# A change to a kernel

A Trainium2 kernel in raw Bass. Each change is traced through the code before it is run; then its result is given, and at the end why.

## The inputs

From the reference program:

~~~python
kernel_name = 'mk_cond_seq_d2_seqx_r4_29cc88'
~~~

The reference program's inputs, by name, type and shape:

~~~text
x: float32 [2, 1024, 288]
cond_1152: float32 [2, 288]
L0_cond_P: float32 [288, 64]
L0_cond_W: float32 [2016, 288]
L0_cond_b: float32 [2016]
L1_cond_qkv_w: float32 [288, 864]
L1_cond_qkv_b: float32 [864]
L1_cond_proj_w: float32 [288, 288]
L1_cond_proj_b: float32 [288]
L1_cond_fc1_w: float32 [288, 1152]
L1_cond_fc1_b: float32 [1152]
L1_cond_fc2_w: float32 [1152, 288]
L1_cond_fc2_b: float32 [288]
L1_cond_ada_w: float32 [288, 1728]
L1_cond_ada_b: float32 [1728]
~~~

## The kernel

This version passes the check below. Parts that the changes do not touch are left out, as marked.

~~~python
from contextlib import ExitStack
import concourse.bass as bass
from concourse import mybir
F32 = mybir.dt.float32
F16 = mybir.dt.float16
ALU = mybir.AluOpType
ACT = mybir.ActivationFunctionType
AX = mybir.AxisListType
B, T, D = 2, 1024, 288
R = 64
H, DH = 16, 18
MLP = 4 * D
P = 128
NT = B * T // P
CH = 512
NCH = B * T // CH
TPC = CH // P
# ... lines 18 to 25 stand in the diff
def build(nc, x, c, pmat, wskew, bskew, qkv_w, qkv_b, proj_w, proj_b, fc1_w, fc1_b, fc2_w, fc2_b, ada_w, ada_b, out):
    with ExitStack() as ctx:
        def sb(name, shape, dt=F32):
            return ctx.enter_context(nc.sbuf_tensor(name, shape, dt))
        def sem(name):
            return ctx.enter_context(nc.semaphore(name))
        psum = ctx.enter_context(nc.psum_tensor("psum", [P, 8, 512], F32))
        bank = [psum[:, i, :] for i in range(8)]
        X = sb("X", [P, NT, D])
# ... lines 35 to 54 stand in the diff
        ident = sb("ident", [P, P])
        ones = sb("ones", [P, P])
        scratch = sb("scratch", [P, 9320])
        used = [0]
        def part(rows, *dims):
            n = 1
            for d in dims:
                n *= d
            a = scratch[0:rows, used[0]:used[0] + n]
            used[0] += n
            if len(dims) == 2:
                a = a.rearrange("p (a b) -> p a b", a=dims[0])
            if len(dims) == 3:
# ... lines 68 to 80 stand in the diff
        SC = part(P, 4, 3, B)
        sc = SC[:, 3]
# ... lines 83 to 99 stand in the diff
        T1 = part(P, R)
        NTs = part(P, R)
        ST = sb("ST", [P, 2, 8, NT])
        MV = sb("MV", [P, 2, NT, 2])
        BN = sb("BN", [P, 2, 6])
        FOUR = sb("FOUR", [1, P], F16)
        SELV = sb("SELV", [P, DH], F16)
# ... lines 107 to 112 left out
        XN = scratch[:, o:o + 2 * TPC * DX].rearrange("p (a t n) -> p a t n", a=2, t=TPC)
# ... lines 114 to 116 left out
        HT = scratch[:, o:o + 5 * CH].bitcast(F16).rearrange("p (a s n) -> p a s n", a=2, s=5)
        o += 5 * CH
        QS = scratch[:, o:o + 4 * CH].bitcast(F16).rearrange("p (a s n) -> p a s n", a=4, s=2)
        assert o + 4 * CH <= 9320
        QKT = [big[:, 14336:22528].bitcast(F16).rearrange("p (w c) -> p w c", w=2),
               big[:, 0:8192].bitcast(F16).rearrange("p (w c) -> p w c", w=2)]
        VT = big[:, 8192:12288].bitcast(F16)
        E = big[:, 12288:12288 + 3 * CH].rearrange("p (a n) -> p a n", a=3)
        CST = big[:, 12288 + 3 * CH:14336].bitcast(F16)
        MASKQ, MASKK = CST[0:8, 0:CH], CST[0:9, CH:2 * CH]
        AO = stage[:, 0:NT * D].rearrange("p (b a e c d) -> p b a e c d", b=B, a=8, e=2, c=8)
        GT = [big[:, 0:NF * CH].bitcast(F16).rearrange("p (s f n) -> p s f n", s=2, f=NF),
# ... lines 129 to 149 stand in the diff
        delta_ready, x_rot = sem("delta_ready"), sem("x_rot")
        weights = sem("weights")
        mod_part = sem("mod_part")
        bn_s, stats, root2, scales = sem("bn_s"), sem("stats"), sem("root2"), sem("scales")
        ht_ones = sem("ht_ones")
        xn_ready, tr_ready, t32_ready, cast_done, split_done = (
            sem(n) for n in ("xn_ready", "tr_ready", "t32_ready", "cast_done", "split_done"))
        qk_ready, qk_high, qk_low = sem("qk_ready"), sem("qk_high"), sem("qk_low")
        qk_out = [sem(f"qk_out{i}") for i in range(4)]
        att_const = sem("att_const")
        att_rows = [sem(f"att_rows{i}") for i in range(2)]
        qk_in = [sem(f"qk_in{i}") for i in range(NCH)]
        v_in = [sem(f"v_in{i}") for i in range(NCH)]
        max_in = [sem(f"max_in{i}") for i in range(NCH)]
        mx_ready, mx_used, mx_half = sem("mx_ready"), sem("mx_used"), sem("mx_half")
        s_ready, exp_done = sem("s_ready"), sem("exp_done")
        vg_psum, vg_ready, pv_ready, o_sum, o_norm = (sem(n) for n in ("vg_psum", "vg_ready", "pv_ready", "o_sum", "o_norm"))
        proj_ready, proj_mul, x_mid = sem("proj_ready"), sem("proj_mul"), sem("x_mid")
        fc1_ready, gelu_sb, g_high, g_low = sem("fc1_ready"), sem("gelu_sb"), sem("g_high"), sem("g_low")
        fc2_ready, y_mul, y_ready = sem("fc2_ready"), sem("y_mul"), sem("y_ready")
# ... lines 170 to 194 stand in the diff
        FB = [bank[2], bank[3], bank[4]]
        YB = [bank[5], bank[6]]
        PARTS = ((0, 0, P), (1, 1, P), (2, 0, P), (3, 1, P), (0, 2, P), (1, 3, P), (4, 4, 98))
        MT = [(126 * m, min(126, 3 * D - 126 * m)) for m in range(7)]
# ... lines 199 to 204 left out
        MROWS = HALVES + 8
        LEAD = 22
        BEHIND = 2
        def operand(n, w, u, g, rows):
            r = R * (n % 2)
            return QKT[n // 2][r:r + rows, w, 4 * u + g:4 * u + g + 64 * P - 63:64]
        block = ctx.enter_context(nc.Block())
        @block.sync
        def _(sp):
            for b, (r0, n) in enumerate(BLK):
                sp.dma_start(PS[0:n, b, :], pmat[r0:r0 + n, :]).then_inc(in_p, 16)
# ... lines 216 to 239 stand in the diff
                    sp.wait_ge(qk_low, idx + 1)
                    sp.dma_start(qkd[:, n, f0:f0 + k, :].rearrange("c f n -> f c n"), QS[0:k, idx % 4, :, :]).then_inc(qk_out[idx % 4], 16)
                for j in range(4):
                    sp.wait_ge(qk_out[j], 16 * len(range(j, NQ * (n + 1), 4)))
            def rows_in(dst, r, n, half, w, s_):
                sp.dma_start(dst[r:r + DH, :].rearrange("p (h c) -> p h c", h=H),
                             qkd[half, n, D * w:D * w + D, :].rearrange("(h d) c -> d h c", h=H)).then_inc(s_, 16)
# ... lines 247 to 253 left out
            def const_rows(n):
                r = R * (n % 2) + HALVES
                for w, k, src in ((0, 8, MASKQ), (1, 9, MASKK)):
                    sp.dma_start(QKT[n // 2][r:r + k, w, :].rearrange("p (h c) -> p h c", h=H),
                                 src.unsqueeze(1).broadcast_to([k, H, CH])).then_inc(att_rows[n // 2], 16)
            def max_row(n):
                sp.wait_ge(mx_half, n + 1)
                r = R * (n % 2) + MROWS
                sp.dma_start(QKT[n // 2][r:r + 1, 0, :].rearrange("p (j u) -> p j u", j=P), MR[:, n, :]).then_inc(max_in[n], 16)
            sp.wait_ge(att_const, 1)
            sp.wait_ge(fill_done, NFILL)
            const_rows(0)
# ... lines 266 to 276 stand in the diff
            qk_rows(2)
            halves_out(3)
            qk_rows(3)
            max_row(0)
            sp.wait_ge(vg_psum, 4)
            v_rows(2)
            max_row(1)
            sp.wait_ge(vg_psum, 8)
            v_rows(3)
            max_row(2)
            max_row(3)
            for t in range(NT):
                sp.wait_ge(y_ready, t + 1)
# ... lines 290 to 296 stand in the diff
            def chain(ins):
                steps[0] += 1
                ins.then_inc(pool_step, 1)
                pool.wait_ge(pool_step, steps[0])
            pool.memset(CT[:, :, :], 0.0).then_inc(ct_clear, 1)
            chain(pool.memset(ident[:, :], 0.0))
            chain(pool.memset(below[:, :], -1.0))
            chain(pool.affine_select(out=ident[:, :], in_=ident[:, :], compare_op=ALU.not_equal, fill=1.0, base=0,
# ... lines 305 to 322 stand in the diff
            chain(pool.memset(lowrow[64:P, :], -1.0))
            chain(pool.affine_select(out=lowrow[96:P, :], in_=lowrow[96:P, :], compare_op=ALU.not_equal, fill=0.0, base=0,
                                     pattern=[[0, 1]], channel_multiplier=1))
            chain(pool.tensor_copy(SELV[:, :], ident[:, 0:DH]))
            for j in (DH, R, R + DH):
# ... lines 328 to 339 stand in the diff
                r = slice(0, 98)
                chain(pool.tensor_scalar(src[r, 2, :], src[r, 2, :], FINE, None, ALU.mult))
# ... lines 342 to 354 stand in the diff
                sel = pool.affine_select(out=dst.rearrange("p (m c) -> p m c", m=8), in_=dst.rearrange("p (m c) -> p m c", m=8),
                                         compare_op=keep, fill=0.0, base=0, pattern=[[-1, 8], [0, 64]], channel_multiplier=1)
                chain(sel) if dst is MASKQ else sel.then_inc(att_const, 1)
        @block.tensor
        def _(pe):
            pe.wait_ge(consts, 1)
            pe.wait_ge(in_p, 48)
# ... lines 362 to 453 stand in the diff
                    pe.wait_ge(g_new, k + 1)
                    if k >= 2:
# ... lines 456 to 477 stand in the diff
            mm.then_inc(rot_psum, 1)
# ... lines 479 to 491 stand in the diff
                if t >= 2:
                    pe.wait_ge(x_rot, t - 1)
                pe.matmul(FILL[t % 2][:, 0:D], ZT[:, P * t:P * t + P], ROT[:, t // 8, :], start=True, stop=True).then_inc(delta_ready, 1)
            def turn(n):
                pe.wait_ge(xn_ready, n + 1)
                for b, (r0, k) in enumerate(BLK):
# ... lines 498 to 500 left out
                    for j in range(TPC):
                        rows = 96 if b == 2 else P
                        mm = pe.transpose(f[0:rows, P * j:P * j + P], XN[:, n % 2, j, r0:r0 + rows], ident[:, :])
                    mm.then_inc(tr_ready, 1)
            def qkv(n):
# ... lines 506 to 508 left out
                for m, (f0, k) in enumerate(MT):
# ... lines 510 to 512 left out
                    for p_, (a_, w_, r) in enumerate(PARTS):
                        mm = pe.matmul(QB[idx % 2][0:k, :], WQ[0:r, w_, f0:f0 + k], HT[0:r, n % 2, a_, :], start=(p_ == 0), stop=(p_ == 6))
# ... lines 515 to 520 left out
            def maxima(s_):
# ... lines 522 to 527 left out
                for g in range(4):
                    mm = pe.matmul(MXB[s_ % 2][:, P * g:P * g + P], operand(n, 0, u, g, MROWS), operand(n, 1, u, g, MROWS),
# ... lines 530 to 577 left out
            def project(n):
# ... lines 579 to 581 left out
                for j in range(TPC):
# ... lines 583 to 585 left out
                    for p_, (a_, w_, r) in enumerate(PARTS):
                        mm = pe.matmul(QB[t % 2][:, 0:D], HT[0:r, n % 2, a_, P * j:P * j + P], WP[0:r, w_, :], start=(p_ == 0), stop=(p_ == 6))
# ... lines 588 to 593 left out
            def fc1(n):
# ... lines 595 to 597 left out
                for m in range(NF):
# ... lines 599 to 601 left out
                    for p_, (a_, w_, r) in enumerate(PARTS):
                        mm = pe.matmul(FB[idx % 3], W1[0:r, w_, P * m:P * m + P], HT[0:r, n % 2, a_, :], start=(p_ == 0), stop=(p_ == 6))
                    mm.then_inc(fc1_ready, 1)
            def fc2(n):
# ... lines 606 to 610 left out
                for j in range(TPC):
# ... lines 612 to 614 left out
                    cols = slice(P * j, P * j + P)
                    for half in range(2):
                        pe.matmul(YB[t % 2][:, 0:D], FOUR[:, :], B2[:, half, :], start=(half == 0), stop=False)
                    for f in range(NF):
                        for a_, w_ in ((0, 0), (1, 0), (0, 1)):
                            mm = pe.matmul(YB[t % 2][:, 0:D], g[:, a_, f, cols], W2[:, w_, f, :], start=False, stop=(f == NF - 1 and w_ == 1))
# ... lines 621 to 627 left out
                    fc2(n - 1)
            fc2(3 * NCH - 1)
        @block.scalar
# ... lines 631 to 691 stand in the diff
            def turn_out(n, l):
                for b in range(3):
                    idx = 3 * n + b
# ... lines 695 to 697 left out
                    rows = 96 if b == 2 else P
                    batch = (n % NCH) // 2
                    src, dst = TRB[idx % 2][0:rows, :], T32[0:rows, idx % 2, :]
                    if l == 0:
                        src = src.rearrange("p (a m v) -> p a m v", a=TPC, m=8)
                        dst = dst.rearrange("p (m a v) -> p a m v", a=TPC, m=8)
                    if l is None:
                        cp = act.mul(dst, src, FINE)
                    else:
                        cp = act.activation(dst, src, ACT.Identity,
                                            scale=MOD[0:rows, 2 * l + 1, b, batch:batch + 1], bias=MOD[0:rows, 2 * l, b, batch:batch + 1])
# ... lines 709 to 755 left out
        def _(dve):
            dve.wait_ge(gram, 1)
            dve.wait_ge(consts, 1)
            dve.tensor_copy(G[:, 0:R], MISC[0:R, 0:R]).then_inc(g_new, 1)
            dve.tensor_copy(A[:, :], PS[0:R, 0, :]).then_inc(a_new, 1)
            dve.wait_ge(g_new, 1)
            dve.wait_ge(a_new, 1)
            def silu_cond():
                dve.wait_ge(silu_e, 1)
                dve.tensor_scalar(SC[:, 1], SC[:, 0], 1.0, None, ALU.add).then_inc(silu_e, 1)
                dve.wait_ge(silu_e, 2)
# ... lines 767 to 819 stand in the diff
            def stat(l, t):
                idx = NT * l + t
                if t >= 2 or l:
                    dve.wait_ge(bn_s, 2 * idx - 2)
                dve.bn_stats(BN[:, t % 2, :], X[:, t, :]).then_inc(bn_s, 1)
# ... lines 825 to 987 left out
def kernel(**inputs):
# ... lines 989 to 994 left out
    for name in _INS:
        a = _np.ascontiguousarray(inputs[name])
        arrays[f"in_{name}_dram"] = a
        args.append(nc.dram_tensor(f"in_{name}_dram", a.shape, _mybir.dt.from_np(a.dtype), kind="ExternalInput").ap())
    args.append(nc.dram_tensor("out_0_dram", (2, 1024, 288), _mybir.dt.float32, kind="ExternalOutput").ap())
# ... lines 1000 to 1002 left out
~~~

## The check

Each version is built for the chip and then run in the instruction-level simulator with its race detector on. The run must end, and the outputs must be finite and agree with the reference within bounds. A version can fail by a data race, a semaphore race, a deadlock, NaN or inf, wrong values, a read of memory that it has not written, or a refusal by the build. The simulator fills memory that was never written with NaN and refuses most reads of bytes that still belong to an earlier tile.

## Change 1, to the kernel above

~~~diff
--- before.py
+++ after.py
@@ -18,8 +18,8 @@
 BLK = ((0, 128), (128, 128), (256, 32))
 NF = MLP // P
 NSKEW = R * (R - 1) // 2
-WROWS = 126
-WTILES = NSKEW // WROWS
+WTILES = 16
+WROWS = NSKEW // WTILES
 SQUARINGS = 16
 FINE = 64.0
 EPS = 1e-6
@@ -35,20 +35,24 @@
         big = sb("big", [P, 22528])
         WL = big[0:WROWS, 0:WTILES * D].rearrange("p (t n) -> p t n", t=WTILES)
         o = WTILES * D
-        WT = big[:, o:o + 3 * (NSKEW + 1)].rearrange("p (b n) -> p b n", b=3)
-        o += 3 * (NSKEW + 1)
         ADA = big[:, o:o + 18 * D].rearrange("p (b n) -> p b n", b=3)
+        o += 18 * D
+        SWP = big[:, o:o + 3 * D].rearrange("p (b n) -> p b n", b=3)
+        o += 3 * D
+        SW1 = big[:, o:o + 12 * D].rearrange("p (b n) -> p b n", b=3)
+        o += 12 * D
+        SCB = big[0:WROWS, o:o + 6 * D].rearrange("p (s b n) -> p s b n", s=3, b=B)
+        assert o + 6 * D <= 22528 - 3 * B * T
         XT = big[:, 22528 - 3 * B * T:22528].rearrange("p (b t) -> p b t", b=3)
         stage = sb("stage", [P, 18 * D])
         SWQ = stage[:, 0:9 * D].rearrange("p (b n) -> p b n", b=3)
         SW2 = stage[:, 9 * D:18 * D].rearrange("p (b n) -> p b n", b=NF)
-        SWP = big[:, 0:3 * D].rearrange("p (b n) -> p b n", b=3)
-        SW1 = big[:, 3 * D:15 * D].rearrange("p (b n) -> p b n", b=3)
+        CB = stage[0:WROWS, 9 * D:11 * D].rearrange("p (b n) -> p b n", b=B)
+        JUNK = stage[0:WROWS, 11 * D:15 * D].rearrange("p (a n) -> p a n", a=4)
         WQ = sb("WQ", [P, 5, 3 * D], F16)
         WP = sb("WP", [P, 5, D], F16)
         W1 = sb("W1", [P, 5, MLP], F16)
         W2 = sb("W2", [P, 2, NF, D], F16)
-        SB2 = big[0:1, 15 * D:16 * D]
         B2 = sb("B2", [1, 2, D], F16)
         GATE = sb("GATE", [P, 2, B, D])
         MOD = sb("MOD", [P, 4, 3, B])
@@ -68,13 +72,15 @@
                 a = a.rearrange("p (a b c) -> p a b c", a=dims[0], b=dims[1])
             return a
         ZT = part(R, B * T)
-        ROW = part(1, NSKEW + 1)
+        SB2 = part(1, D)
+        VR = part(WROWS, 2, B, WTILES)
+        BR = part(WROWS, WTILES)
         ADAB = part(1, 6 * D)
         ROT = part(R, B, D)
         below = part(R, R)
         lowrow = sb("lowrow", [P, 1])
         TWO = part(P, P)
-        MI = part(P, 3, P)
+        II = part(P, P)
         PS = part(P, 3, R)
         PT2 = part(P, D)
         CT = part(P, 3, B)
@@ -83,17 +89,16 @@
         G = part(R, 2 * R)
         A = part(R, R)
         RI = part(R, R)
-        HALF = part(R, R)
+        SG = part(R, R)
         RHO = part(R, R)
         ROWS = part(R, 4, R)
         CG = part(R, R)
         CA = part(R, R)
         RA = part(R, R)
-        TR = part(R, 2, R)
+        DJ = part(R, 2, R)
         dg = part(R, 8)
         V2 = part(P, R)
-        LT = part(R, B, R)
-        LM = part(R, B, R)
+        UP = part(R, B, R)
         NEGI = part(R, R)
         XX = part(P, 2 * R)
         YY = part(P, 2, 2 * R)
@@ -129,21 +134,25 @@
               big[:, NF * CH:2 * NF * CH].bitcast(F16).rearrange("p (s f n) -> p s f n", s=2, f=NF)]
         G32 = big[:, 2 * NF * CH:2 * NF * CH + 2 * CH].rearrange("p (a n) -> p a n", a=2)
         YT = big[:, 2 * (NF + 1) * CH:2 * (NF + 1) * CH + 6 * D].rearrange("p (a n) -> p a n", a=6)
+        vd = nc.dram_tensor("skew_entries", [B, NSKEW], F32, kind="Internal").ap()
         qkd = nc.dram_tensor("qkv_halves", [2, NCH, 3 * D, CH], F16, kind="Internal").ap()
-        in_p, in_c, in_w, in_row, in_ada, in_adab, in_wt = (sem(n) for n in ("in_p", "in_c", "in_w", "in_row", "in_ada", "in_adab", "in_wt"))
+        in_p, in_c, in_cb, in_w, in_br, in_ada, in_adab = (sem(n) for n in ("in_p", "in_c", "in_cb", "in_w", "in_br", "in_ada", "in_adab"))
+        in_wq, in_wp, in_w1, in_w2 = (sem(n) for n in ("in_wq", "in_wp", "in_w1", "in_w2"))
         in_x = [sem(f"in_x{i}") for i in range(NCH)]
         consts = sem("consts")
         pool_step = sem("pool_step")
         ct_clear = sem("ct_clear")
         silu_e = sem("silu_e")
         silu = sem("silu")
+        cb_e, cb_done = sem("cb_e"), sem("cb_done")
+        v_sum, v_all, v_out_done, up_clear, up_in = sem("v_sum"), sem("v_all"), sem("v_out_done"), sem("up_clear"), sem("up_in")
         gram = sem("gram")
         state0 = sem("state0")
         piv_row, piv_inv, gcoef, g_new = sem("piv_row"), sem("piv_inv"), sem("gcoef"), sem("g_new")
         rho_ready, row_ready = sem("rho_ready"), sem("row_ready")
-        a_row, a_sum, a_piv, acoef, a_new, a_sign = sem("a_row"), sem("a_sum"), sem("a_piv"), sem("acoef"), sem("a_new"), sem("a_sign")
+        a_row, a_piv, acoef, a_new, a_sign = sem("a_row"), sem("a_piv"), sem("acoef"), sem("a_new"), sem("a_sign")
         fill_ready, fill_done = sem("fill_ready"), sem("fill_done")
-        skew_raw, skew_sb, skew_low, skew_psum, skew_ready = sem("skew_raw"), sem("skew_sb"), sem("skew_low"), sem("skew_psum"), sem("skew_ready")
+        skew_psum, skew_ready = sem("skew_psum"), sem("skew_ready")
         exp_psum, exp_sb = sem("exp_psum"), sem("exp_sb")
         diag, root, basis = sem("diag"), sem("root"), sem("basis")
         rot_psum, rot_sb = sem("rot_psum"), sem("rot_sb")
@@ -170,25 +179,29 @@
         y_out = [sem(f"y_out{i}") for i in range(6)]
         xn_main = sem("xn_main")
         PIV = [bank[0], bank[1]]
-        AROW = bank[2]
+        AROW = [bank[2], bank[5]]
         FILL = [bank[3], bank[4]]
-        SKEW = bank[5]
         EXPM = bank[6]
         MISC = bank[7]
-        FPT, FW, FX, FZ, FG, FM = 0, 1, 13, 25, 29, 33
-        NFILL = 34
-        fill_step = {1: [0]}
-        for n in range(12):
-            fill_step.setdefault(2 + n, []).append(FW + n)
-            fill_step.setdefault(20 + n, []).append(FX + n)
-        for n in range(4):
-            fill_step.setdefault(36 + 4 * n, []).append(FZ + n)
-            fill_step.setdefault(53 + 2 * n, []).append(FG + n)
-        fill_step.setdefault(61, []).append(FM)
-        SKEW_AT = 15
-        EXP_AT = SKEW_AT + R // 4 + 1
-        NEXP = 4 + SQUARINGS
+        work = ["P'", (0, 0), (0, 1), (0, 2)]
+        for i in range(1, NCH):
+            work += [(i, 0), (i - 1, 3), (i, 1), (i, 2)]
+        work += ["mod", (NCH - 1, 3)]
+        FG = len(work)
+        NFILL = FG + 4
+        XDONE = [work.index((i, 2)) + 1 for i in range(NCH)]
+        pieces = []
+        for n, w in enumerate(work):
+            pieces += [(n, p_) for p_ in range(2 if w == "P'" else 12 if w == "mod" else 6 if w[1] == 3 else 4)]
+        last_piece = {n: i for i, (n, _) in enumerate(pieces)}
+        FIRST = 5
+        PER = 3
+        V_AT = 4
+        V_PER = 2
+        EXP_AT = 38
+        NEXP = 3 + SQUARINGS
         LAG = 2
+        assert FIRST + len(pieces) // PER < R + LAG
         TRB = [bank[0], bank[1]]
         QB = [bank[2], bank[3]]
         MXB, SB, VB, PO = [bank[0], bank[1]], [bank[2], bank[3]], bank[4], [bank[5], bank[6]]
@@ -216,24 +229,34 @@
             sp.wait_ge(ct_clear, 1)
             for b, (r0, n) in enumerate(BLK):
                 sp.dma_start(CT[0:n, b, :], c[:, r0:r0 + n].rearrange("b p -> p b"), allow_slow_non_contiguous=True).then_inc(in_c, 16)
-            sp.dma_start(WL, wskew.rearrange("(t p) n -> p t n", p=WROWS)).then_inc(in_w, 16)
-            sp.dma_start(ROW[:, 1:], bskew.rearrange("(a n) -> a n", a=1)).then_inc(in_row, 16)
+            sp.dma_start(CB, c.unsqueeze(0).broadcast_to([WROWS, B, D])).then_inc(in_cb, 16)
+            sp.dma_start(WL, wskew.rearrange("(p t) n -> p t n", p=WROWS)).then_inc(in_w, 16)
             for i in range(NCH):
                 b, a = divmod(TPC * i, 8)
                 sp.dma_start(X[:, TPC * i:TPC * i + TPC, :], x[b].rearrange("(p a) d -> p a d", a=8)[:, a:a + TPC, :]).then_inc(in_x[i], 16)
+            sp.dma_start(BR, bskew.rearrange("(p t) -> p t", p=WROWS)).then_inc(in_br, 16)
+            def staged(w, bias, dst, s_):
+                sp.dma_start(dst[:, 0:2, :], w[0:2 * P, :].rearrange("(b p) n -> p b n", p=P)).then_inc(s_, 16)
+                for g in range(3):
+                    sp.dma_start(dst[32 * g:32 * g + 32, 2, :], w[2 * P:D, :]).then_inc(s_, 16)
+                for g in range(2):
+                    sp.dma_start(dst[96 + g:97 + g, 2, :], bias.rearrange("(a n) -> a n", a=1)).then_inc(s_, 16)
+            staged(qkv_w, qkv_b, SWQ, in_wq)
             sp.dma_start(ADAB[:, :], ada_b.rearrange("(a n) -> a n", a=1)).then_inc(in_adab, 16)
             for b, (r0, n) in enumerate(BLK):
                 sp.dma_start(ADA[0:n, b, :], ada_w[r0:r0 + n, :]).then_inc(in_ada, 16)
-            for w, bias, dst in ((qkv_w, qkv_b, SWQ), (proj_w, proj_b, SWP), (fc1_w, fc1_b, SW1)):
-                if w is proj_w:
-                    sp.wait_ge(fill_done, FX)
-                sp.dma_start(dst[:, 0:2, :], w[0:2 * P, :].rearrange("(b p) n -> p b n", p=P)).then_inc(in_wt, 16)
-                for g in range(3):
-                    sp.dma_start(dst[32 * g:32 * g + 32, 2, :], w[2 * P:D, :]).then_inc(in_wt, 16)
-                for g in range(2):
-                    sp.dma_start(dst[96 + g:97 + g, 2, :], bias.rearrange("(a n) -> a n", a=1)).then_inc(in_wt, 16)
-            sp.dma_start(SW2, fc2_w.rearrange("(b p) n -> p b n", p=P)).then_inc(in_wt, 16)
-            sp.dma_start(SB2[:, :], fc2_b.rearrange("(a n) -> a n", a=1)).then_inc(in_wt, 16)
+            sp.wait_ge(v_all, 1)
+            sp.dma_start(vd.rearrange("b (p t) -> p b t", p=WROWS), VR[:, 1]).then_inc(v_out_done, 16)
+            sp.wait_ge(v_out_done, 16)
+            sp.wait_ge(up_clear, 1)
+            for i in range(R - 1):
+                at = i * (2 * R - 1 - i) // 2
+                sp.dma_start(UP[i:i + 1, :, i + 1:R], vd[:, at:at + R - 1 - i].unsqueeze(0),
+                             allow_slow_non_contiguous=True).then_inc(up_in, 16)
+            sp.dma_start(SW2, fc2_w.rearrange("(b p) n -> p b n", p=P)).then_inc(in_w2, 16)
+            sp.dma_start(SB2[:, :], fc2_b.rearrange("(a n) -> a n", a=1)).then_inc(in_w2, 16)
+            staged(proj_w, proj_b, SWP, in_wp)
+            staged(fc1_w, fc1_b, SW1, in_w1)
             def halves_out(n):
                 for m, (f0, k) in enumerate(MT):
                     idx = NQ * n + m
@@ -266,11 +289,11 @@
             const_rows(1)
             halves_out(0)
             qk_rows(0)
+            sp.wait_ge(weights, 8)
             v_rows(0)
             halves_out(1)
             qk_rows(1)
             v_rows(1)
-            sp.wait_ge(weights, 6)
             const_rows(2)
             const_rows(3)
             halves_out(2)
@@ -290,7 +313,6 @@
                 sp.dma_start(out[t // 8].rearrange("(p a) d -> p a d", a=8)[:, t % 8, :], YT[:, t % 6, :]).then_inc(y_out[t % 6], 16)
             for j in range(6):
                 sp.wait_ge(y_out[j], 16 * len(range(j, NT, 6)))
-        N_WT = 16 * (3 * 6 + 2)
         @block.gpsimd
         def _(pool):
             steps = [0]
@@ -305,18 +327,15 @@
                                      pattern=[[-1, P]], channel_multiplier=1))
             chain(pool.affine_select(out=below[:, :], in_=below[:, :], compare_op=ALU.is_gt, fill=0.0, base=0,
                                      pattern=[[-1, R]], channel_multiplier=1))
-            chain(pool.memset(WT[:, :, 0:1], 0.0))
-            chain(pool.memset(ROW[:, 0:1], 0.0))
             chain(pool.memset(ones[:, :], 1.0))
             pool.tensor_copy(G[:, R:2 * R], ident[0:R, 0:R]).then_inc(consts, 1)
             pool.wait_ge(consts, 1)
             chain(pool.tensor_scalar(TWO[:, :], ident[:, :], 2.0, None, ALU.mult))
             chain(pool.tensor_scalar(NEGI[:, :], ident[0:R, 0:R], -1.0, None, ALU.mult))
-            for m in range(3):
-                for g in range(2):
-                    for h in range(2):
-                        chain(pool.tensor_scalar(MI[R * g:R * g + R, m, R * h:R * h + R],
-                                                 ident[R * g:R * g + R, R * g:R * g + R], 4.0 - m, None, ALU.mult))
+            pool.memset(UP[:, :, :], 0.0).then_inc(up_clear, 1)
+            for g in range(2):
+                for h in range(2):
+                    chain(pool.tensor_copy(II[R * g:R * g + R, R * h:R * h + R], ident[R * g:R * g + R, R * g:R * g + R]))
             pool.memset(MOD[:, :, :, :], 0.0).then_inc(consts, 1)
             pool.wait_ge(consts, 2)
             chain(pool.memset(lowrow[:, :], 0.0))
@@ -328,12 +347,8 @@
                 chain(pool.tensor_tensor(SELV[:, :], SELV[:, :], ident[:, j:j + DH], ALU.add))
             chain(pool.memset(VG[:, :, :, DH:DH + 1], 1.0))
             chain(pool.memset(FOUR[:, :], FINE))
-            pool.wait_ge(skew_sb, 2)
-            for b in range(B):
-                pool.affine_select(out=LM[:, b, :], in_=LT[:, b, :], compare_op=ALU.is_gt, fill=0.0, base=0,
-                                   pattern=[[-1, R]], channel_multiplier=1).then_inc(skew_low, 1)
-            pool.wait_ge(in_wt, N_WT)
-            for src, dst, n in ((SWQ, WQ, 3 * D), (SWP, WP, D), (SW1, W1, MLP)):
+            for src, dst, n, s_ in ((SWQ, WQ, 3 * D, in_wq), (SWP, WP, D, in_wp), (SW1, W1, MLP, in_w1)):
+                pool.wait_ge(s_, 96)
                 chain(pool.tensor_scalar(src[:, 0:2, :], src[:, 0:2, :], FINE, None, ALU.mult))
                 chain(pool.tensor_copy(dst[:, 0:2, :], src[:, 0:2, :]))
                 pool.tensor_tensor(dst[:, 2:4, :], src[:, 0:2, :], dst[:, 0:2, :], ALU.subtract).then_inc(weights, 1)
@@ -342,13 +357,13 @@
                 chain(pool.tensor_copy(dst[r, 4, :], src[r, 2, :]))
                 chain(pool.tensor_scalar(dst[r, 4, :], dst[r, 4, :], lowrow[r, :], None, ALU.mult))
                 pool.tensor_tensor(dst[r, 4, :], src[r, 2, :], dst[r, 4, :], ALU.add).then_inc(weights, 1)
+            pool.wait_ge(in_w2, 32)
             chain(pool.tensor_scalar(SW2, SW2, FINE, None, ALU.mult))
             chain(pool.tensor_copy(W2[:, 0], SW2))
             pool.tensor_tensor(W2[:, 1], SW2, W2[:, 0], ALU.subtract).then_inc(weights, 1)
             chain(pool.tensor_scalar(SB2[:, :], SB2[:, :], FINE, None, ALU.mult))
             chain(pool.tensor_copy(B2[:, 0], SB2[:, :]))
             pool.tensor_tensor(B2[:, 1], SB2[:, :], B2[:, 0], ALU.subtract).then_inc(weights, 1)
-            pool.wait_ge(fill_done, NFILL)
             chain(pool.memset(MASKK, MROW))
             for dst, value, keep in ((MASKQ, MASK[0], ALU.is_equal), (MASKK[0:8], MASK[1], ALU.not_equal)):
                 chain(pool.memset(dst, value))
@@ -362,92 +377,68 @@
             for b, (r0, n) in enumerate(BLK):
                 mm = pe.matmul(MISC[0:R, 0:R], PS[0:n, b, :], PS[0:n, b, :], start=(b == 0), stop=(b == 2))
             mm.then_inc(gram, 1)
-            def filler(n):
-                if n >= 2:
+            def filler(n, p_):
+                f = FILL[n % 2]
+                if p_ == 0 and n >= 2:
                     pe.wait_ge(fill_done, n - 1)
-                f = FILL[n % 2]
-                if n == FPT:
-                    for g in range(2):
-                        for b, (r0, k) in enumerate(BLK):
-                            mm = pe.matmul(f[R * g:R * g + R, r0:r0 + k], PS[0:k, b, :], ident[0:k, 0:k], start=True, stop=True)
-                elif n < FX:
-                    q, b = divmod(n - FW, 3)
-                    if n == FW:
-                        pe.wait_ge(in_w, 16)
-                    r0, k = BLK[b]
-                    for j in range(4):
-                        mm = pe.transpose(f[0:k, WROWS * j:WROWS * j + WROWS], WL[:, 4 * q + j, r0:r0 + k], ident[0:WROWS, 0:WROWS])
-                elif n < FZ:
-                    i, b = divmod(n - FX, 3)
-                    if b == 0:
+                if work[n] == "P'":
+                    for b, (r0, k) in enumerate(BLK):
+                        mm = pe.matmul(f[R * p_:R * p_ + R, r0:r0 + k], PS[0:k, b, :], ident[0:k, 0:k], start=True, stop=True)
+                elif work[n] != "mod" and work[n][1] < 3:
+                    i, b = work[n]
+                    if b == 0 and p_ == 0:
                         pe.wait_ge(in_x[i], 16)
                     r0, k = BLK[b]
-                    for j in range(TPC):
-                        mm = pe.transpose(f[0:k, P * j:P * j + P], X[:, TPC * i + j, r0:r0 + k], ident[:, :])
-                elif n < FG:
-                    i = n - FZ
-                    pe.wait_ge(fill_done, FX + 3 * i + 3)
-                    for b, (r0, k) in enumerate(BLK):
-                        mm = pe.matmul(f[0:R, :], PS[0:k, b, :], XT[0:k, b, CH * i:CH * i + CH], start=(b == 0), stop=(b == 2))
-                elif n < FM:
-                    g, b = divmod(n - FG, 2)
-                    if n == FG:
+                    mm = pe.transpose(f[0:k, P * p_:P * p_ + P], X[:, TPC * i + p_, r0:r0 + k], ident[:, :])
+                elif work[n] != "mod":
+                    i = work[n][0]
+                    if p_ == 0:
+                        pe.wait_ge(fill_done, XDONE[i])
+                    half, b = divmod(p_, 3)
+                    r0, k = BLK[b]
+                    c0 = CH * i + CH // 2 * half
+                    mm = pe.matmul(f[0:R, CH // 2 * half:CH // 2 * (half + 1)], PS[0:k, b, :], XT[0:k, b, c0:c0 + CH // 2], start=(b == 0), stop=(b == 2))
+                else:
+                    if p_ == 0:
                         pe.wait_ge(in_ada, 48)
                         pe.wait_ge(in_adab, 16)
                         pe.wait_ge(silu, 1)
-                    cols = slice((2 + 3 * g) * D, (3 + 3 * g) * D)
+                    v, mb = divmod(p_, 3)
+                    c0, m = BLK[mb]
+                    o_ = f[0:m, (v * 3 + mb) * B:(v * 3 + mb) * B + B]
+                    c0 += (0, 1, 3, 4)[v] * D
                     for kb, (r0, k) in enumerate(BLK):
-                        pe.matmul(f[:, 0:D], sc[0:k, kb, b:b + 1].broadcast_to([k, P]), ADA[0:k, kb, cols], start=(kb == 0), stop=False)
-                    mm = pe.matmul(f[:, 0:D], ones[0:1, :], ADAB[:, cols], start=False, stop=True)
-                else:
-                    for v, vec in enumerate((0, 1, 3, 4)):
-                        for mb, (c0, m) in enumerate(BLK):
-                            for rep in range(3 if mb == 2 else 1):
-                                o_ = f[32 * rep:32 * rep + m, (v * 3 + mb) * B:(v * 3 + mb) * B + B]
-                                cols = slice(vec * D + c0, vec * D + c0 + m)
-                                for kb, (r0, k) in enumerate(BLK):
-                                    pe.matmul(o_, ADA[0:k, kb, cols], sc[0:k, kb, :], start=(kb == 0), stop=False)
-                                mm = pe.matmul(o_, ADAB[:, cols], ones[0:1, 0:B], start=False, stop=True)
-                mm.then_inc(fill_ready, 1)
-            def skew_rows(q):
-                if q == 0:
-                    pe.wait_ge(fill_done, FX)
-                    pe.wait_ge(silu, 1)
-                    pe.wait_ge(in_row, 16)
-                for i in range(4 * q, 4 * q + 4):
-                    at = i * (2 * R - 1 - i) // 2 - i
-                    o_ = SKEW[0:R, B * i:B * i + B]
-                    for kb, (r0, k) in enumerate(BLK):
-                        pe.matmul(o_, WT[0:k, kb, at:at + R], sc[0:k, kb, :], start=(kb == 0), stop=False)
-                    mm = pe.matmul(o_, ROW[:, at:at + R], ones[0:1, 0:B], start=False, stop=True)
-                if q == R // 4 - 1:
-                    mm.then_inc(skew_raw, 1)
+                        pe.matmul(o_, ADA[0:k, kb, c0:c0 + m], sc[0:k, kb, :], start=(kb == 0), stop=False)
+                    mm = pe.matmul(o_, ADAB[:, c0:c0 + m], ones[0:1, 0:B], start=False, stop=True)
+                if pieces[last_piece[n]] == (n, p_):
+                    mm.then_inc(fill_ready, 1)
+            def gate(n):
+                f = FILL[n % 2]
+                pe.wait_ge(fill_done, n - 1)
+                g, b = divmod(n - FG, 2)
+                cols = slice((2 + 3 * g) * D, (3 + 3 * g) * D)
+                for kb, (r0, k) in enumerate(BLK):
+                    pe.matmul(f[:, 0:D], sc[0:k, kb, b:b + 1].broadcast_to([k, P]), ADA[0:k, kb, cols], start=(kb == 0), stop=False)
+                pe.matmul(f[:, 0:D], ones[0:1, :], ADAB[:, cols], start=False, stop=True).then_inc(fill_ready, 1)
             def skew_matrix():
                 pe.wait_ge(consts, 2)
-                pe.wait_ge(skew_low, 2)
+                pe.wait_ge(up_in, 16 * (R - 1))
                 for b in range(B):
                     o_ = EXPM[R * b:R * b + R, 0:R]
-                    pe.matmul(o_, LM[:, b, :], ident[0:R, 0:R], start=True, stop=False)
-                    mm = pe.matmul(o_, NEGI[:, :], LM[:, b, :], start=False, stop=True)
+                    pe.matmul(o_, ident[0:R, 0:R], UP[:, b, :], start=True, stop=False)
+                    mm = pe.matmul(o_, UP[:, b, :], NEGI[:, :], start=False, stop=True)
                 mm.then_inc(skew_psum, 1)
             def exp_step(n):
                 if n == 0:
-                    pe.wait_ge(consts, 2)
                     pe.wait_ge(skew_ready, 2)
-                else:
-                    pe.wait_ge(exp_sb, n)
-                src = YY[:, (n + 1) % 2, :]
+                pe.wait_ge(exp_sb, n + 1)
+                src = YY[:, n % 2, :]
                 for b in range(B):
                     g = slice(R * b, R * b + R)
                     for h in range(2):
                         cols = slice(R * h, R * h + R)
-                        if n < 3:
-                            pe.matmul(EXPM[g, cols], ident[g, g], MI[g, n, cols], start=True, stop=False)
-                        elif n >= 4:
-                            pe.matmul(EXPM[g, cols], TWO[g, g], src[g, cols], start=True, stop=False)
-                        lhs = (XX if n < 4 else src)[g, R - R * h:2 * R - R * h]
-                        rhs = ident[g, g] if n == 0 else src[g, cols]
-                        mm = pe.matmul(EXPM[g, cols], lhs, rhs, start=(n == 3), stop=True)
+                        lhs = (XX if n < 3 else src)[g, R - R * h:2 * R - R * h]
+                        mm = pe.matmul(EXPM[g, cols], lhs, src[g, cols], start=True, stop=True)
                 mm.then_inc(exp_psum, 1)
             for k in range(R + LAG):
                 if k < R:
@@ -456,22 +447,28 @@
                         pe.wait_ge(row_ready, k - 1)
                     pe.matmul(PIV[k % 2][0:R, k:R + k + 1], ident[0:R, k:k + 1].broadcast_to([R, R]), G[:, k:R + k + 1],
                               start=True, stop=True).then_inc(piv_row, 1)
+                own = pieces[max(0, PER * (k - FIRST)):max(0, PER * (k - FIRST + 1))]
+                for n, p_ in own[:1]:
+                    filler(n, p_)
                 j = k - LAG
-                if j >= 0:
+                if 0 <= j < R - 1:
+                    one = ident[0:R, j:j + 1].broadcast_to([R, R])
+                    pe.wait_ge(row_ready, j + 1)
+                    pe.matmul(AROW[j % 2][0:R, j:R], one, ROWS[:, j % 4, j:R], start=True, stop=False)
                     pe.wait_ge(a_new, j + 1)
-                    pe.matmul(AROW[0:R, j:R], ident[0:R, j:j + 1].broadcast_to([R, R]), A[:, j:R],
-                              start=True, stop=True).then_inc(a_row, 1)
-                for n in fill_step.get(k, ()):
-                    filler(n)
-                if SKEW_AT <= k < SKEW_AT + R // 4:
-                    skew_rows(k - SKEW_AT)
+                    pe.matmul(AROW[j % 2][0:R, j:R], NEGI[:, j:j + 1].broadcast_to([R, R]), A[:, j:R], start=False, stop=False)
+                    pe.wait_ge(a_sign, j + 1)
+                    pe.matmul(AROW[j % 2][0:R, j:R], SG[:, j:j + 1].broadcast_to([R, R]), A[:, j:R],
+                              start=False, stop=True).then_inc(a_row, 1)
+                for n, p_ in own[1:]:
+                    filler(n, p_)
                 if k == EXP_AT:
                     skew_matrix()
                 if EXP_AT < k <= EXP_AT + NEXP:
                     exp_step(k - EXP_AT - 1)
             pe.wait_ge(basis, 2)
-            pe.wait_ge(exp_sb, NEXP)
-            last = YY[:, (NEXP + 1) % 2, :]
+            pe.wait_ge(exp_sb, NEXP + 1)
+            last = YY[:, NEXP % 2, :]
             for b in range(B):
                 g = slice(R * b, R * b + R)
                 mm = pe.matmul(EXPM[g, 0:R], last[g, R:2 * R], V2[g, :], start=True, stop=True)
@@ -479,13 +476,15 @@
             pe.wait_ge(rot_sb, 1)
             for b in range(B):
                 g = slice(R * b, R * b + R)
-                mm = pe.matmul(SKEW[g, 0:R], T1[g, :], V2[g, :], start=True, stop=True)
+                mm = pe.matmul(MISC[g, 0:R], T1[g, :], V2[g, :], start=True, stop=True)
             mm.then_inc(rot_psum, 1)
             pe.wait_ge(rot_sb, 2)
             for b in range(B):
                 g = slice(R * b, R * b + R)
                 mm = pe.matmul(PIV[b][0:R, 0:D], NTs[g, :], PT2[g, :], start=True, stop=True)
             mm.then_inc(rot_psum, 1)
+            for n in range(FG, NFILL):
+                gate(n)
             pe.wait_ge(rot_sb, 4)
             pe.wait_ge(fill_done, NFILL)
             for t in range(NT):
@@ -631,61 +630,55 @@
         def _(act):
             act.wait_ge(in_c, 48)
             act.activation(SC[:, 0], CT[:, :, :], ACT.Exp, scale=-1.0).then_inc(silu_e, 1)
+            act.wait_ge(in_cb, 16)
+            act.activation(SCB[:, 0], CB, ACT.Exp, scale=-1.0).then_inc(cb_e, 1)
+            act.wait_ge(cb_e, 1)
+            act.activation(SCB[:, 1], SCB[:, 0], ACT.Copy, bias=1.0).then_inc(cb_e, 1)
             def fill_out(n):
                 act.wait_ge(fill_ready, n + 1)
                 f = FILL[n % 2]
-                if n == FPT:
-                    cp = act.copy(PT2[:, :], f[:, 0:D])
-                elif n < FX:
-                    q, b = divmod(n - FW, 3)
-                    k = BLK[b][1]
-                    cp = act.copy(WT[0:k, b, 1 + 4 * WROWS * q:1 + 4 * WROWS * (q + 1)], f[0:k, 0:4 * WROWS])
-                elif n < FZ:
-                    i, b = divmod(n - FX, 3)
-                    k = BLK[b][1]
-                    cp = act.copy(XT[0:k, b, CH * i:CH * i + CH], f[0:k, :])
-                elif n < FG:
-                    i = n - FZ
-                    cp = act.copy(ZT[:, CH * i:CH * i + CH], f[0:R, :])
-                elif n < FM:
+                if n >= FG:
                     g, b = divmod(n - FG, 2)
                     cp = act.mul(GATE[:, g, b, :], f[:, 0:D], 1.0 / (FINE * FINE))
+                elif work[n] == "P'":
+                    cp = act.copy(PT2[:, :], f[:, 0:D])
+                elif work[n] != "mod":
+                    i, b = work[n]
+                    if b < 3:
+                        k = BLK[b][1]
+                        cp = act.copy(XT[0:k, b, CH * i:CH * i + CH], f[0:k, :])
+                    else:
+                        cp = act.copy(ZT[:, CH * i:CH * i + CH], f[0:R, :])
                 else:
                     act.wait_ge(consts, 2)
                     fv = f[:, 0:24].rearrange("p (v m b) -> p v m b", v=4, b=B)
-                    for v in range(4):
-                        for m, rows in ((slice(0, 2), P), (slice(2, 3), 96)):
-                            cp = act.activation(MOD[0:rows, v, m, :], fv[0:rows, v, m, :], ACT.Copy, scale=FINE,
-                                                bias=FINE if v % 2 else 0.0)
-                            if (v, rows) != (3, 96):
+                    for q in range(2):
+                        cp = act.activation(MOD[:, q:4:2, 0:2, :], fv[:, q:4:2, 0:2, :], ACT.Copy, scale=FINE, bias=FINE * q)
+                        for rep in range(3):
+                            cp = act.activation(MOD[32 * rep:32 * rep + 32, q:4:2, 2, :], fv[0:32, q:4:2, 2, :], ACT.Copy, scale=FINE, bias=FINE * q)
+                            if rep < 2 or q == 0:
                                 cp.then_inc(mod_part, 1)
                 cp.then_inc(fill_done, 1)
             for k in range(R + LAG + 1):
-                if k < R:
+                if k < R - 1:
                     act.wait_ge(piv_inv, k + 1)
-                    act.activation(RHO[:, k:k + 1], RI[:, k:k + 1], ACT.Sqrt, scale=4.0).then_inc(rho_ready, 1)
+                    act.activation(RHO[:, k:k + 1], RI[:, k:k + 1], ACT.Sqrt, scale=1.0).then_inc(rho_ready, 1)
                     act.wait_ge(rho_ready, k + 1)
                     act.wait_ge(g_new, k + 2)
                     if k >= 4:
                         act.wait_ge(a_new, k - 2)
                     act.activation(ROWS[:, k % 4, k:R], PIV[k % 2][0:R, k:R], ACT.Copy, scale=RHO[:, k:k + 1]).then_inc(row_ready, 1)
-                for n in fill_step.get(k - 1, ()):
-                    fill_out(n)
-                if k == SKEW_AT + R // 4:
-                    act.wait_ge(skew_raw, 1)
-                    sk = SKEW[0:R, 0:B * R].rearrange("p (i b) -> p b i", b=B)
-                    for b in range(B):
-                        act.copy(LT[:, b, :], sk[:, b, :]).then_inc(skew_sb, 1)
+                for n, i in last_piece.items():
+                    if FIRST + i // PER == k - 1:
+                        fill_out(n)
                 if k == EXP_AT + 1:
                     act.wait_ge(skew_psum, 1)
                     for h in range(2):
                         act.mul(XX[:, R * h:R * h + R], EXPM[:, 0:R], (1 - 2 * h) * 2.0 ** -SQUARINGS).then_inc(skew_ready, 1)
-                if EXP_AT + 1 < k <= EXP_AT + 1 + NEXP:
-                    n = k - EXP_AT - 2
-                    act.wait_ge(exp_psum, n + 1)
-                    act.mul(YY[:, n % 2, :], EXPM[:, 0:2 * R], 1.0 / (4 - n) if n < 3 else 1.0).then_inc(exp_sb, 1)
             act.wait_ge(diag, 2)
             act.activation(dg[:, 2:3], dg[:, 0:1], ACT.Sqrt, scale=1.0).then_inc(root, 1)
+            for n in range(FG, NFILL):
+                fill_out(n)
             def norm_root(l):
                 act.wait_ge(stats, l + 1)
                 act.activation(ST[:, l, 1, :], ST[:, l, 0, :], ACT.Sqrt).then_inc(root2, 1)
@@ -767,53 +760,93 @@
                 dve.reciprocal(SC[:, 2], SC[:, 1]).then_inc(silu_e, 1)
                 dve.wait_ge(silu_e, 3)
                 dve.tensor_tensor(SC[:, 3], SC[:, 2], CT[:, :, :], ALU.mult).then_inc(silu, 1)
+            def silu_rows():
+                dve.wait_ge(cb_e, 2)
+                dve.reciprocal(SCB[:, 2], SCB[:, 1]).then_inc(cb_e, 1)
+                dve.wait_ge(cb_e, 3)
+                dve.tensor_tensor(SCB[:, 2], SCB[:, 2], CB, ALU.mult).then_inc(cb_done, 1)
+            def skew_entries(t):
+                if t == 0:
+                    dve.wait_ge(in_w, 16)
+                    dve.wait_ge(cb_done, 1)
+                for b in range(B):
+                    n = B * t + b
+                    if n >= 4:
+                        dve.wait_ge(v_sum, n - 3)
+                    dve.tensor_tensor_reduce(JUNK[:, n % 4, :], WL[:, t, :], SCB[:, 2, b, :], 1.0, 0.0, ALU.mult, ALU.add,
+                                             VR[:, 0, b, t:t + 1]).then_inc(v_sum, 1)
+            def sign(j):
+                dve.scalar_tensor_tensor(out=SG[:, j:j + 1], in0=A[:, j:j + 1], scalar=0.0, in1=TWO[0:R, j:j + 1],
+                                         op0=ALU.is_ge, op1=ALU.mult).then_inc(a_sign, 1)
+            def exp_out(n):
+                dst = YY[:, (n + 1) % 2, :]
+                if n == -1:
+                    dve.wait_ge(skew_ready, 2)
+                    op = dve.scalar_tensor_tensor(out=dst, in0=XX[:, :], scalar=0.25, in1=II[:, :], op0=ALU.mult, op1=ALU.add)
+                else:
+                    dve.wait_ge(exp_psum, n + 1)
+                    if n < 2:
+                        op = dve.scalar_tensor_tensor(out=dst, in0=EXPM[:, 0:2 * R], scalar=1.0 / (3 - n), in1=II[:, :], op0=ALU.mult, op1=ALU.add)
+                    elif n == 2:
+                        op = dve.tensor_copy(dst, EXPM[:, 0:2 * R])
+                    else:
+                        dve.wait_ge(exp_sb, n + 1)
+                        op = dve.scalar_tensor_tensor(out=dst, in0=YY[:, n % 2, :], scalar=2.0, in1=EXPM[:, 0:2 * R], op0=ALU.mult, op1=ALU.add)
+                op.then_inc(exp_sb, 1)
+            dve.wait_ge(consts, 2)
+            sign(0)
             for k in range(R + LAG):
-                g, j = k < R, k - LAG
-                if g:
+                j = k - LAG
+                if k < R:
                     dve.wait_ge(piv_row, k + 1)
                     dve.reciprocal(RI[:, k:k + 1], PIV[k % 2][0:R, k:k + 1]).then_inc(piv_inv, 1)
-                if j >= 0:
-                    dve.wait_ge(a_row, j + 1)
-                    dve.tensor_scalar(HALF[:, j:j + 1], AROW[0:R, j:j + 1], 0.0, 0.5, ALU.is_ge, ALU.subtract).then_inc(a_sign, 1)
-                if g:
+                if k < R - 1:
                     dve.wait_ge(piv_inv, k + 1)
                     dve.tensor_scalar(CG[:, k:k + 1], G[:, k:k + 1], RI[:, k:k + 1], below[:, k:k + 1], ALU.mult, ALU.mult).then_inc(gcoef, 1)
-                if j >= 0:
-                    dve.wait_ge(row_ready, j + 1)
-                    dve.wait_ge(a_sign, j + 1)
-                    dve.scalar_tensor_tensor(out=TR[:, j % 2, j:R], in0=ROWS[:, j % 4, j:R], scalar=HALF[:, j:j + 1],
-                                             in1=AROW[0:R, j:R], op0=ALU.mult, op1=ALU.add).then_inc(a_sum, 1)
-                if g:
                     dve.wait_ge(gcoef, k + 1)
                     dve.scalar_tensor_tensor(out=G[:, k + 1:R + k + 1], in0=PIV[k % 2][0:R, k + 1:R + k + 1], scalar=CG[:, k:k + 1],
                                              in1=G[:, k + 1:R + k + 1], op0=ALU.mult, op1=ALU.add).then_inc(g_new, 1)
-                if j >= 0:
-                    dve.wait_ge(a_sum, j + 1)
-                    dve.reciprocal(RA[:, j:j + 1], TR[:, j % 2, j:j + 1]).then_inc(a_piv, 1)
+                if 0 <= j < R - 1:
+                    dve.wait_ge(a_row, j + 1)
+                    dve.reciprocal(RA[:, j:j + 1], AROW[j % 2][0:R, j:j + 1]).then_inc(a_piv, 1)
                     dve.wait_ge(a_piv, j + 1)
                     dve.tensor_scalar(CA[:, j:j + 1], A[:, j:j + 1], RA[:, j:j + 1], below[:, j:j + 1], ALU.mult, ALU.mult).then_inc(acoef, 1)
                     dve.wait_ge(acoef, j + 1)
-                    lo = min(j + 1, R - 1)
-                    dve.scalar_tensor_tensor(out=A[:, lo:R], in0=TR[:, j % 2, lo:R], scalar=CA[:, j:j + 1],
-                                             in1=A[:, lo:R], op0=ALU.mult, op1=ALU.add).then_inc(a_new, 1)
+                    dve.scalar_tensor_tensor(out=A[:, j + 1:R], in0=AROW[j % 2][0:R, j + 1:R], scalar=CA[:, j:j + 1],
+                                             in1=A[:, j + 1:R], op0=ALU.mult, op1=ALU.add).then_inc(a_new, 1)
+                    dve.wait_ge(a_new, j + 2)
+                    sign(j + 1)
                 if k == 2:
                     silu_cond()
-            dve.wait_ge(a_new, R + 1)
-            for n, src in ((0, RI), (1, HALF)):
-                dve.tensor_tensor_reduce(TR[:, n, :], src[:, :], ident[0:R, 0:R], 1.0, 0.0, ALU.mult, ALU.add, dg[:, n:n + 1]).then_inc(diag, 1)
+                    silu_rows()
+                if V_AT <= k < V_AT + WTILES:
+                    skew_entries(k - V_AT)
+                if k == V_AT + WTILES:
+                    dve.wait_ge(v_sum, B * WTILES)
+                    dve.wait_ge(in_br, 16)
+                    dve.tensor_tensor(VR[:, 1], VR[:, 0], BR.unsqueeze(1).broadcast_to([WROWS, B, WTILES]), ALU.add).then_inc(v_all, 1)
+                if EXP_AT < k <= EXP_AT + NEXP + 1:
+                    exp_out(k - EXP_AT - 2)
+            if EXP_AT + NEXP + 1 >= R + LAG:
+                exp_out(NEXP - 1)
+            dve.wait_ge(a_sign, R)
+            dve.wait_ge(piv_inv, R)
+            for n, src in ((0, RI), (1, SG)):
+                dve.tensor_tensor_reduce(DJ[:, n, :], src[:, :], ident[0:R, 0:R], 1.0, 0.0, ALU.mult, ALU.add, dg[:, n:n + 1]).then_inc(diag, 1)
             dve.wait_ge(root, 1)
             dve.wait_ge(diag, 2)
             dve.reciprocal(dg[:, 3:4], dg[:, 2:3]).then_inc(root, 1)
             dve.wait_ge(root, 2)
             dve.tensor_scalar(dg[:, 4:5], dg[:, 3:4], dg[:, 0:1], dg[:, 2:3], ALU.mult, ALU.add).then_inc(root, 1)
-            dve.wait_ge(root, 3)
-            dve.wait_ge(g_new, R + 1)
+            dve.tensor_scalar(dg[:, 5:6], dg[:, 1:2], 0.5, 0.5, ALU.mult, ALU.subtract).then_inc(root, 1)
+            dve.wait_ge(root, 4)
+            dve.wait_ge(g_new, R)
             for g in range(2):
-                dve.tensor_scalar(V2[R * g:R * g + R, :], G[:, R:2 * R], dg[:, 4:5], dg[:, 1:2], ALU.mult, ALU.mult).then_inc(basis, 1)
+                dve.tensor_scalar(V2[R * g:R * g + R, :], G[:, R:2 * R], dg[:, 4:5], dg[:, 5:6], ALU.mult, ALU.mult).then_inc(basis, 1)
             dve.wait_ge(rot_psum, 1)
             dve.tensor_copy(T1[:, :], EXPM[:, 0:R]).then_inc(rot_sb, 1)
             dve.wait_ge(rot_psum, 2)
-            dve.tensor_copy(NTs[:, :], SKEW[:, 0:R]).then_inc(rot_sb, 1)
+            dve.tensor_copy(NTs[:, :], MISC[:, 0:R]).then_inc(rot_sb, 1)
             dve.wait_ge(rot_psum, 3)
             for b in range(B):
                 dve.tensor_copy(ROT[:, b, :], PIV[b][0:R, 0:D]).then_inc(rot_sb, 1)
~~~

### Trace

1. The hunks in diff order:
- Constants: WTILES 16, WROWS 2016/16 = 126.
- `big`/`stage`: WT removed; SWP, SW1, SCB, CB and JUNK placed.
- Scratch: SB2, VR, BR, II, SG, DJ, UP added; ROW, MI, HALF, TR, LT, LM dropped.
- Semaphores: in_wq/wp/w1/w2, in_cb, in_br, cb_*, v_*, up_* added; in_row, in_wt, a_sum and skew_raw/sb/low dropped.
- Banks: AROW is banks 2 and 5; SKEW gone; `work`/`pieces` replace `fill_step`.
- Sync: CB, BR and staged loads, the vd round trip, 63 UP rows, `weights` 8.
- Pool: II, UP clear, per-weight waits; the fill_done wait before MASKK removed.
- PE: pieces, gates at the end, a three-matmul AROW, new exp.
- ScalarE: SCB, fill_out, MOD writes with `mod_part`, ROWS.
- VectorE: skew entries, signs, exp_out, basis.

2. Do the buffers fit? `big`: WL 4608, ADA to 9792, SWP to 10656, SW1 to 14112, SCB to 15840, against 22528 - 6144 = 16384. Scratch parts add up to about 7286 of 9320 words. Both fit.

3. Does MASKK at 14080:14336 of `big`, now written without the fill_done wait, hit live data? It overlaps SW1's tail and SCB[:,0]. Pool itself reads SW1 earlier in its queue, and before MASKK it waits on the `pool_step` counts of later chained instructions. SCB[:,0] is read by ScalarE before cb_e 2; Pool's `wait_ge(in_w2, 32)` follows sync's `wait_ge(v_all, 1)`, which follows cb_done. XT starts at 16384. Ordered.

4. CB (stage 9D:11D) and JUNK (11D:15D) lie under SW2. SW2's DMA is issued after v_all, and v_all's instruction waits `v_sum` 32 = 2*16. VT (8192:12288) overlaps ADA, SWP and SW1; `v_rows(0)` now follows `weights` 8, which is 2*3 + 1 + 1. `fill_done` 22 precedes const_rows, so ADA's gate reads are over. Closed.

5. Elimination counts. g_new: 1 + 63 = 64, and PE at k=63 waits 64. row_ready reaches 63; a_new reaches 64; a_sign is sign(0) plus 63 = 64. PE at j=62 waits row_ready 63, a_new 63, a_sign 63. AROW[j%2] reuse: the reads of j-2 raise a_new to j, and PE waited for a_new j at its previous trip. ROWS slot k%4: ScalarE waits a_new k-2, which update k-4 raises. The counts agree.

6. Is the algebra kept? SG's diagonal is 2 or 0, so AROW holds ROWS - A + SG*A, that is ROWS ± A. The old TR differs by an overall sign, which cancels in CA*AROW. `dg[:,1]*0.5 - 0.5`, computed into column 5, gives ±0.5 as HALF did. RHO now scales by 1 where the former 4 cancelled the 0.5. Same result.

7. Filler schedule: `work` has 4 + 12 + 2 = 18 items, FG = 18, NFILL = 22. Pieces: 2 + 48 + 24 + 12 = 86, and 5 + 28 = 33 < 66. First trip k=5 issues P' 0, 1 and (0,0) piece 0. A middle case: an item ending in PE step k' is drained by ScalarE at k'+1, after piv_inv k'+2, whose PIV matmul stands before the fillers of PE step k'+1. A reuse two items later starts at least four pieces on, so no cycle. The Z groups put halves in columns 0:256 and 256:512 one after another; the PSUM page says first_mm clears bits and not data, so half 0 survives.

8. Skew and exp: the sync engine writes vd, waits v_out_done 16, clears through up_clear, then issues 63 rows; PE waits `16 * (R - 1)`. U - Uᵀ matches the old Lᵀ - L. exp_out(-1) at k=39 raises exp_sb to 1, exp_step(0) at PE k=39 waits it; the last exp_out(18) is at k=58. NEXP = 19, final wait 20 = 1 + 19. Closed.

9. The MOD evacuation. Old loop: four v by two m, eight activations, each incrementing `mod_part` except `(v, rows) == (3, 96)`; that gives 7, with the eighth carrying `fill_done`. New loop, q=0: `cp = act.activation(MOD[:, q:4:2, 0:2, :]...)` is made, then `cp` is overwritten by rep 0. Reps 0, 1, 2 each increment: 3. q=1: the wide write again has no increment; reps 0 and 1 increment: 5. Rep 2 carries fill_done.

10. Who covers the two wide writes of MOD? Eight activations are still made, and seven would precede the last, but only five signal. Nothing printed increments `mod_part` elsewhere, and no changed line alters a wait on it; its declaration is unchanged. A waiter, if there is one, is in left-out, unchanged lines, presumably before `turn_out` reads `scale=MOD[...]` and `bias=MOD[...]` on the same engine. The passing version could raise the count to exactly 7, signalling every write but the last, so a wait covering all its writes must be for 7.

11. With 7 wanted and 5 delivered, ScalarE would stop at such a wait. T32 is then never filled for the first modulated turn, PE and sync stall behind it, and the run cannot end. Were the unseen threshold 5 or less, the wide writes would instead reach `turn_out` unsignalled, a race; that threshold would not have covered the old seven writes.

12. Are the operands of that block legal otherwise? The copies from PSUM rows 0:32 to MOD rows 32 and 64 stay at quadrant starts, reads are of rows written by `o_ = f[0:m, ...]` with m 128 or 32, and the waits on `fill_ready` cover all 12 pieces. Nothing earlier fails there.

13. Weighing: space, aliasing, elimination and exponential close. The `mod_part` count fell from 7 to 5 with no wait changed. The forecast is a hang at the wait on `mod_part`; the lesser possibility is a race on MOD's first two blocks.

Verdict before the run: it deadlocks (chance of passing: 10 in 100).

### Result

The version failed with a data race.

~~~text
RaceCondition: Single-core race (core 0)
WRITE(scratch) without proper synchronization with prior op READ(scratch) which is Pool instruction #56, but this WRITE is only synchronized with Pool instructions through #20.
Prior Instruction I-419 :  PL TensorTensor wait:S[pool_step]>=39 out=[dt.float16@B2_set+288:[[576, 1], [1, 288]]] in=[dt.float32@scratch_set+2048:[[9320, 1], [1, 288]], dt.float16@B2_set:[[576, 1], [1, 288]]] op=AluOpType.subtract  update:S[weights]++1
Current Instruction I-6069 : DVE TensorScalarPtr out=[dt.float32@scratch_set+2112:[[9320, 128], [1, 288]]] in=[dt.float32@X_set+1728:[[4608, 128], [1, 288]], dt.float32@MV_set+12:[[64, 128], [1, 1]], dt.float32@ST_set+102:[[256, 128], [1, 1]]] op0=AluOpType.subtract reverse0=False op1=AluOpType.mult reverse1=False apply_transpose=False is_tensor_scalar_addr=False is_scalar_tensor_tensor=False is_tensor_tensor_scan=False negate_second_output=False  update:S[xn_main]++1
~~~

## Trying a fix

The current DVE write, at scratch column 2112, is `XN[:, 1, 2]` for X tile 6 (1728 = 6*288). The offset fits XN starting at column 0 with DX = 352, so it covers 2112:2400. The prior Pool read is the last B2 subtract, on SB2. The change put `SB2 = part(1, D)` right after ZT's 2048 columns, at 2048:2336, and nothing makes the VectorE await `weights` 8 before this write. One repair is to put SB2 outside the reused scratch. Its old slice of `big`, 4320:4608, serves: WL's reads there end before `v_all`, which sync awaits before SB2's DMA, and sync writes QKT[1] only after `weights` 8. VectorE's wait lines are unprinted. No other late Pool read of scratch is printed. Separately, `mod_part` gets 5 increments where it got 7; in case an unseen wait needs 7, both wide MOD writes signal too.

~~~diff
--- before.py
+++ after.py
@@ -73,5 +73,5 @@
             return a
         ZT = part(R, B * T)
-        SB2 = part(1, D)
+        SB2 = big[0:1, 15 * D:16 * D]
         VR = part(WROWS, 2, B, WTILES)
         BR = part(WROWS, WTILES)
@@ -654,5 +654,5 @@
                     fv = f[:, 0:24].rearrange("p (v m b) -> p v m b", v=4, b=B)
                     for q in range(2):
-                        cp = act.activation(MOD[:, q:4:2, 0:2, :], fv[:, q:4:2, 0:2, :], ACT.Copy, scale=FINE, bias=FINE * q)
+                        act.activation(MOD[:, q:4:2, 0:2, :], fv[:, q:4:2, 0:2, :], ACT.Copy, scale=FINE, bias=FINE * q).then_inc(mod_part, 1)
                         for rep in range(3):
                             cp = act.activation(MOD[32 * rep:32 * rep + 32, q:4:2, 2, :], fv[0:32, q:4:2, 2, :], ACT.Copy, scale=FINE, bias=FINE * q)
~~~

SB2 leaves the columns that XN reuses, and the existing waits on `v_all` and `weights` 8 bound its new life in `big`. Scratch shrinks by 288 columns, so its later parts shift; their reads end before the rotation is applied. `mod_part` reaches 7 again, all on ScalarE in order. The main risk is another overlay or count in unprinted lines that the first race hid; a pass is likelier than not. Chance of passing: 76 in 100.

The patched version passed the check.

The run confirms that moving SB2 cures the reported race; it was not run on a chip. It undoes one placement, gives up no overlap, and adds no wait. The extra `mod_part` increment is a guess at left-out lines: no run tested it alone or shows that a wait "needs 7". Not all the shifted parts' "reads end before the rotation is applied": the rotation matmuls themselves read `ROT[:, t // 8, :]`.

## Why change 1 failed

The rule, from the checker's message, is that a write needs an ordering behind earlier reads of its bytes by another engine. Before the change SB2 lay in `big`, apart from XN, so this pair needed no wait.

A chip can be harmed: the Trainium skill's page "Trainium Architecture — The Big Picture" calls unsynchronised concurrent access a real hazard. Normalised values could enter the fc2 bias, or the late load and Pool's scaling could overwrite XN.

The trace in hindsight. Step 2's sums hold, but it checked sizes only. No step compared SB2's new place with the second layout over scratch.

The printed code gave bounds. PE reads XN to column 256 + 96 = 352, so `2 * TPC * DX` is at least 2816; HT and QS add 2560 and 2048. Under `assert o + 4 * CH <= 9320`, with XN in front of both, XN starts no later than 1896. Any such start puts 2048:2336 under XN itself, while the new order loads SB2 after the UP rows. Step 4 recounted `weights` 8 but applied it only to VT.

Step 9 counted five `mod_part` increments correctly. Steps 10 and 11 then assumed an unseen wait and took it to be for 7, on the view that each write must signal for itself. The increments are on one in-order engine, and the checker's wording, "only synchronized with Pool instructions through #20", likely means that a later signal covers that engine's earlier instructions. If so, a wait that counts the eighth write's `fill_done` covers the seven before it, and beside such a wait a smaller threshold on `mod_part` was possible without a race. The failing run stopped at another fault, and the patched version restores 7, so neither run shows a hang from five.

Step 13 counted space and aliasing as closed, which the reported race contradicts, and forecast a hang in place of the race.

To carry over. When a buffer moves into memory that carries a second, later layout, compare its columns with every later view and find the wait that puts the first later write after the buffer's last read, especially if its load was also moved later.
